# A change to a kernel

A Trainium2 kernel in Tile. Each change is traced through the code before it is run; then its result is given, and at the end why.

## The inputs

The reference program's inputs, by name, type and shape:

~~~text
L0_attn_x: float32 [4, 512, 256]
L0_attn_wq_codes: float32 [256, 2048]
L0_attn_wq_scales: float32 [8, 2048]
L0_attn_bq: float32 [2048]
L0_attn_wk_codes: float32 [256, 2048]
L0_attn_wk_scales: float32 [8, 2048]
L0_attn_bk: float32 [2048]
L0_attn_wv_codes: float32 [256, 2048]
L0_attn_wv_scales: float32 [8, 2048]
L0_attn_bv: float32 [2048]
L0_attn_wo_codes: float32 [2048, 256]
L0_attn_wo_scales: float32 [64, 256]
L0_attn_bo: float32 [256]
L0_ffn_router_w: float32 [64, 256]
L0_ffn_router_bias: float32 [64]
L0_ffn_gate_w: float32 [64, 64, 256]
L0_ffn_up_w: float32 [64, 64, 256]
L0_ffn_down_w: float32 [64, 256, 64]
L0_ffn_sh_gate_w: float32 [2, 256, 256]
L0_ffn_sh_up_w: float32 [2, 256, 256]
L0_ffn_sh_down_w: float32 [2, 256, 256]
~~~

## The kernel

This version passes the check below. Lines that stand in the diff are not repeated here, as marked.

~~~python
# ... lines 1 to 4 stand in the diff
from concourse.masks import make_identity
from concourse._compat import with_exitstack
F32 = mybir.dt.float32
FR = mybir.dt.float32r
BF = mybir.dt.bfloat16
U32 = mybir.dt.uint32
AF = mybir.ActivationFunctionType
ALU = mybir.AluOpType
AX = mybir.AxisListType
PSUM = bass.MemoryType.PSUM
DRAM = bass.MemoryType.DRAM
B, S, D = 4, 512, 256
H, HD = 16, 128
N = B * S
NT = N // 128
TB = S // 128
# ... lines 21 to 39 stand in the diff
        PE.matmul(o, lhsT=lh, rhs=rl, start=False, stop=False)
# ... lines 41 to 56 stand in the diff
    POOL.memset(mhalf, -0.5)
    ones = const.tile([128, 128], BF)
    POOL.memset(ones, 1.0)
    trif = const.tile([128, 128], F32)
    POOL.memset(trif, 1.0)
# ... lines 62 to 122 stand in the diff
                PE.matmul(lg3[:, i, :], lhsT=xf[:, c, i * 128:(i + 1) * 128], rhs=rw[:, c, :],
# ... lines 124 to 216 stand in the diff
        tk = pool.tile([128, G], F32, name="tk")
# ... lines 218 to 417 stand in the diff
    ins, args = {}, []
    for name, v in arrays.items():
        v = np.ascontiguousarray(v)
        ins[f"in_{name}"] = v
        args.append(nc.dram_tensor(f"in_{name}", v.shape, mybir.dt.from_np(v.dtype), kind="ExternalInput").ap())
    args.append(nc.dram_tensor("out_0", (B, S, D), F32, kind="ExternalOutput").ap())
    with tile.TileContext(nc) as tc:
        macaron_kernel(tc, *args)
    r = run_bass_kernel_spmd(nc, [ins], core_ids=[0])
    return r.results[0]["out_0"]
~~~

## The check

Each version is built for the chip and then run in the instruction-level simulator with its race detector on. The run must end, and the outputs must be finite and agree with the reference within bounds. A version can fail by a data race, a semaphore race, a deadlock, NaN or inf, wrong values, a read of memory that it has not written, or a refusal by the build. The simulator fills memory that was never written with NaN and refuses most reads of bytes that still belong to an earlier tile. Tile gives a tile its slot at its first write; tiles of one tag take their slots in the order in which the code first writes them, while other ready work may be reordered; a deadlock over slots is found when the kernel is built. The race detector takes semaphore waits and drains, with what follows from them, as order. Queue order serves between TensorE's matmuls and transposes, except in the row-tile case below; on another engine it does not order a compute instruction's write after an earlier compute instruction's read, whatever the distance. It also counts as data races, when nothing orders them, two engines on one PSUM bank and 32-partition quadrant, reads included; two matmuls from different row tiles of one tiling mode into one bank and quadrant; and two Pool instructions in which different Q7 cores both read or both write the same 16 partitions, the cores being counted from each operand's start partition. A wait on an engine's compute instruction covers its earlier compute instructions. Most reads of SBUF or PSUM bytes last written under another tensor's name are refused, padding included.

## Change 1, to the kernel above

~~~diff
--- before.py
+++ after.py
@@ -1,4 +1,5 @@
 from contextlib import ExitStack
+from itertools import cycle
 import concourse.bass as bass
 import concourse.tile as tile
 from concourse import mybir
@@ -21,19 +22,22 @@
 E, K, F, CAP = 64, 4, 64, 32
 G = E // 4
 NSLOT = E * CAP
+XW = D + 2 * E
 NEG = -3.0e38
 ISQ = 1.0 / (HD ** 0.5)
 EPS = 1e-5
+XB, HB, WB, PB, TBUF, SH2, WE1, WE2, NSA = 3, 1, 2, 5, 3, 2, 5, 8, 2
 @with_exitstack
-def macaron_kernel(ctx, tc, x_in, wc_in, ws_in, bqkv_in, rows_in, rw_in, gu_in, dn_in, sh_in, out):
+def macaron_kernel(ctx, tc, x_in, cqk_in, sqk_in, cvo_in, svo_in, bqkv_in, rows_in, rw_in, gu_in, dn_in, sh_in, out):
     nc = tc.nc
     PE, ACT, DVE, POOL = nc.tensor, nc.scalar, nc.vector, nc.gpsimd
     const = ctx.enter_context(tc.tile_pool(name="const", bufs=1))
     common = ctx.enter_context(tc.tile_pool(name="common", bufs=1))
     psum = ctx.enter_context(tc.tile_pool(name="psum", bufs=1, space=PSUM))
     dram = ctx.enter_context(tc.tile_pool(name="dram", bufs=1, space=DRAM))
-    def bank(tag, bufs):
-        t = psum.tile([128, 512], F32, name=tag, tag=tag, bufs=bufs)
+    NB = dict(pj=3, s=2, pt=2, av=1)
+    def bank(tag):
+        t = psum.tile([128, 512], F32, name=tag, tag=tag, bufs=NB[tag])
         return t
     def mm3(o, lh, ll, rh, rl, start, stop):
         PE.matmul(o, lhsT=lh, rhs=rh, start=start, stop=False)
@@ -41,16 +45,15 @@
         PE.matmul(o, lhsT=ll, rhs=rh, start=False, stop=stop)
     xs = const.tile([128, NT, D], F32)
     xv = x_in.rearrange("b (i p) d -> p (b i) d", p=128)
-    for b in range(B):
-        nc.sync.dma_start(xs[:, b * TB:(b + 1) * TB, :], xv[:, b * TB:(b + 1) * TB, :])
+    for t in range(TB):
+        (nc.sync if t % 2 == 0 else nc.scalar).dma_start(xs[:, t, :], xv[:, t, :])
     rw = const.tile([128, 2, E], F32)
-    nc.sync.dma_start(rw, rw_in)
+    nc.scalar.dma_start(rw, rw_in)
     rbias = const.tile([128, E], F32)
     nc.sync.dma_start(rbias, rows_in[0:1, 0:E].partition_broadcast(128))
-    obias = const.tile([128, D], F32)
-    nc.sync.dma_start(obias, rows_in[0:1, E:E + D].partition_broadcast(128))
     bqkv = const.tile([128, 3, H], F32)
     nc.sync.dma_start(bqkv, bqkv_in)
+    obias = const.tile([128, D], F32)
     ident = const.tile([128, 128], F32)
     make_identity(nc, ident)
     mhalf = const.tile([128, TB], F32)
@@ -62,61 +65,68 @@
     POOL.affine_select(out=trif, in_=trif, pattern=[[1, 128]], compare_op=ALU.is_gt, fill=0.0, base=0, channel_multiplier=-1)
     tri = const.tile([128, 128], BF)
     DVE.scalar_tensor_tensor(tri, ident, -64.0, trif, ALU.mult, ALU.add)
-    key0 = const.tile([128, TB, E], F32)
-    POOL.iota(key0, pattern=[[0, TB], [-CAP, E]], base=NSLOT - 64, channel_multiplier=0, allow_small_or_imprecise_dtypes=True)
-    ramp = const.tile([128, NT], F32)
-    POOL.iota(ramp, pattern=[[-128, NT]], base=N, channel_multiplier=-1, allow_small_or_imprecise_dtypes=True)
+    rampr = const.tile([E, S], F32)
+    POOL.iota(rampr, pattern=[[-1, S]], base=N, channel_multiplier=0, allow_small_or_imprecise_dtypes=True)
+    t4 = const.tile([128, NT], F32)
+    POOL.iota(t4, pattern=[[K * 128, NT]], base=0, channel_multiplier=K, allow_small_or_imprecise_dtypes=True)
+    before = const.tile([E, E], BF)
+    POOL.tensor_copy(before, trif[0:E, 0:E])
+    identb = const.tile([128, 128], BF)
+    POOL.tensor_copy(identb, ident)
     mask4 = const.tile([128, 4], F32)
-    POOL.memset(mask4, 0.5)
+    POOL.memset(mask4, 1.0)
     POOL.affine_select(out=mask4, in_=mask4, pattern=[[-32, 4]], compare_op=ALU.is_ge, fill=0.0, base=0, channel_multiplier=1)
     POOL.affine_select(out=mask4, in_=mask4, pattern=[[32, 4]], compare_op=ALU.is_ge, fill=0.0, base=31, channel_multiplier=-1)
-    zrow = const.tile([1, D + E], F32)
-    POOL.memset(zrow, 0.0)
+    zrow = const.tile([1, XW], F32)
+    POOL.memset(zrow[:, 0:D + E], 0.0)
+    POOL.memset(zrow[:, D + E:XW], float(N * K))
+    zero = const.tile([128, D], F32)
+    POOL.memset(zero, 0.0)
     shh = const.tile([128, 3072], FR)
     shl = const.tile([128, 3072], FR)
-    xw_d = [dram.tile([N + 1, D + E], F32, name=f"xw{f}") for f in range(2)]
-    y_d = [dram.tile([NSLOT + 1, D], F32, name=f"y{f}") for f in range(2)]
-    wq_d = dram.tile([8, 128, 2, 2048], F32)
-    for f in range(2):
-        nc.sync.dma_start(y_d[f][NSLOT:NSLOT + 1, :], zrow[:, 0:D])
-        nc.sync.dma_start(xw_d[f][N:N + 1, :], zrow)
-    rt = []
-    for f in range(2):
-        rt.append(dict(
-            slot=const.tile([128, NT, K], U32, name=f"slot{f}", tag="slot", bufs=2),
-            cnt=None,
-            top=None,
-        ))
-    def layernorm(b, tag):
+    xw_d = [dram.tile([N + 1, XW], F32, name=f"xw{f}") for f in range(2)]
+    z_d = [dram.tile([N * K, D], F32, name=f"z{f}") for f in range(2)]
+    wqk_d = dram.tile([H, 128, 1024], F32)
+    wvo_d = dram.tile([H // 2, 2, 128, 1024], F32)
+    rt = [dict(cnt=None, top=None) for f in range(2)]
+    nx = {}
+    def layernorm(b, key, ffn, tag="pj"):
         mv = common.tile([128, TB, 2], F32, name="mv", bufs=2)
+        rs = common.tile([128, TB], F32, name="rs", bufs=2)
+        rstd = common.tile([128, TB], F32, name="rstd", bufs=2)
         for i in range(TB):
             st = common.tile([128, 6], F32, name="st", bufs=2)
             DVE.bn_stats(st, xs[:, b * TB + i, :])
             DVE.bn_aggr(mv[:, i, :], st)
-        rs = common.tile([128, TB], F32, name="rs", bufs=2)
         DVE.tensor_scalar(rs, mv[:, :, 1], EPS, None, ALU.add)
-        rstd = common.tile([128, TB], F32, name="rstd", bufs=2)
         POOL.tensor_tensor(rstd, rs, mhalf, ALU.pow)
+        yield
         xn = common.tile([128, TB, D], F32, name="xn", bufs=1)
         for i in range(TB):
             DVE.tensor_scalar(xn[:, i, :], xs[:, b * TB + i, :], mv[:, i, 0:1], rstd[:, i:i + 1], ALU.subtract, ALU.mult)
-        xh = common.tile([128, 2, S], FR, name="xh", bufs=2)
-        xl = common.tile([128, 2, S], FR, name="xl", bufs=2)
-        xf = common.tile([128, 2, S], F32, name="xf", bufs=1) if tag == "ffn" else None
+        yield
+        xh = common.tile([128, 2, S], FR, name="xh", bufs=XB)
+        xl = common.tile([128, 2, S], FR, name="xl", bufs=XB)
+        xf = common.tile([128, 2, S], F32, name="xf", bufs=1) if ffn else None
         for c in range(2):
-            p = bank("pj", 2)
+            p = bank(tag)
             for i in range(TB):
                 PE.transpose(p[:, i * 128:(i + 1) * 128], xn[:, i, c * 128:(c + 1) * 128], ident)
-            if xf is not None:
+            if ffn:
                 ACT.copy(xf[:, c, :], p)
             ACT.copy(xh[:, c, :], p)
-            DVE.tensor_tensor(xl[:, c, :], p, xh[:, c, :].bitcast(F32), ALU.subtract)
-        return xn, xf, xh, xl
-    def routing(f, b, xn, xf):
+            if ffn:
+                POOL.tensor_tensor(xl[:, c, :], xf[:, c, :], xh[:, c, :].bitcast(F32), ALU.subtract)
+            else:
+                DVE.tensor_tensor(xl[:, c, :], p, xh[:, c, :].bitcast(F32), ALU.subtract)
+            yield
+        nx[key] = (xn, xf, xh, xl)
+    def routing(f, b, tag="pj"):
         R = rt[f]
+        xn, xf, _, _ = nx[f, b]
         nc.sync.dma_start(
             xw_d[f][b * S:(b + 1) * S, 0:D].rearrange("(i p) d -> p i d", p=128), xn)
-        lg = bank("pj", 2)
+        lg = bank(tag)
         lg3 = lg[:, 0:TB * E].rearrange("p (i e) -> p i e", e=E)
         for i in range(TB):
             for c in range(2):
@@ -124,93 +134,97 @@
                           start=c == 0, stop=c == 1)
         lb = common.tile([128, TB, E], F32, name="lb")
         DVE.tensor_tensor(lb, lg3, rbias[:, None, :].to_broadcast([128, TB, E]), ALU.add)
-        m8 = common.tile([128, TB, 8], F32, name="m8")
-        for i in range(TB):
-            DVE.max(m8[:, i, :], lb[:, i, :])
-        POOL.memset(m8[:, :, K:8], NEG)
-        mr = common.tile([128, TB, E], F32, name="mr")
-        for i in range(TB):
-            DVE.match_replace(mr[:, i, :], m8[:, i, :], lb[:, i, :], -3.3e38)
-        sel = common.tile([128, TB, E], BF, name="sel")
-        DVE.tensor_tensor(sel, lb, mr, ALU.not_equal)
         mx = common.tile([128, TB], F32, name="mx")
         DVE.tensor_reduce(mx, lg3, AX.X, ALU.max)
         ex = common.tile([128, TB, E], F32, name="ex")
         DVE.tensor_tensor(ex, lg3, mx[:, :, None].to_broadcast([128, TB, E]), ALU.subtract)
+        yield
+        m8 = common.tile([128, TB, 8], F32, name="m8")
+        for i in range(TB):
+            DVE.max(m8[:, i, :], lb[:, i, :])
+        POOL.memset(m8[:, :, K:8], NEG)
+        mr = common.tile([128, TB, E], F32, name="mr")
+        for i in range(TB):
+            DVE.match_replace(mr[:, i, :], m8[:, i, :], lb[:, i, :], -3.3e38)
+        sel = common.tile([128, TB, E], BF, name="sel")
+        DVE.tensor_tensor(sel, lb, mr, ALU.not_equal)
+        yield
+        tp = psum.tile([128, 1024], BF, name="selp", tag=tag, bufs=NB[tag])
+        for i in range(TB):
+            PE.transpose(tp[0:E, i * 128:(i + 1) * 128], sel[:, i, :], identb)
+        wk = common.tile([E, CAP + S], F32, name="wk")
+        if R["top"] is None:
+            POOL.memset(wk[:, 0:CAP], 0.0)
+        else:
+            DVE.tensor_copy(wk[:, 0:CAP], R["top"])
+        DVE.scalar_tensor_tensor(wk[:, CAP:CAP + S], rampr, float(-b * S), tp[0:E, 0:S], ALU.add, ALU.mult)
+        selt = common.tile([E, S], BF, name="selt")
+        ACT.copy(selt, tp[0:E, 0:S])
+        top = common.tile([E, CAP], F32, name="top", bufs=2)
+        for r in range(CAP // 8):
+            DVE.max(top[:, 8 * r:8 * r + 8], wk)
+            if r < CAP // 8 - 1:
+                DVE.match_replace(wk, top[:, 8 * r:8 * r + 8], wk, -1.0)
+        R["top"] = top
+        yield
+        wd = common.tile([128, TB, 2, E], F32, name="wd")
         ACT.activation(ex, ex, AF.Exp)
         DVE.tensor_tensor(ex, ex, sel, ALU.mult)
         sm = common.tile([128, TB], F32, name="sm")
         DVE.tensor_reduce(sm, ex, AX.X, ALU.add)
         rsm = common.tile([128, TB], F32, name="rsm")
         DVE.reciprocal(rsm, sm)
-        DVE.tensor_tensor(ex, ex, rsm[:, :, None].to_broadcast([128, TB, E]), ALU.mult)
+        DVE.scalar_tensor_tensor(wd[:, :, 0, :], ex, 0.5, rsm[:, :, None].to_broadcast([128, TB, E]), ALU.mult, ALU.mult)
+        kp = bank(tag)
+        kp3 = kp[:, 0:TB * E].rearrange("p (i e) -> p i e", e=E)
+        for i in range(TB):
+            PE.matmul(kp3[:, i, :], lhsT=selt[:, i * 128:(i + 1) * 128], rhs=before, start=True, stop=True)
+        DVE.tensor_tensor(wd[:, :, 1, :], kp3, t4[:, b * TB:(b + 1) * TB, None].to_broadcast([128, TB, E]), ALU.add)
         nc.sync.dma_start(
-            xw_d[f][b * S:(b + 1) * S, D:D + E].rearrange("(i p) e -> p i e", p=128), ex)
-        pre = common.tile([128, TB, E], BF, name="pre")
-        if R["cnt"] is None:
-            POOL.memset(pre[:, 0, :], 0.0)
-        else:
-            DVE.tensor_copy(pre[:, 0, :], R["cnt"])
-        for i in range(1, TB):
-            DVE.tensor_tensor(pre[:, i, :], pre[:, i - 1, :], sel[:, i - 1, :], ALU.add)
-        cnt = common.tile([128, E], BF, name="cnt", bufs=2)
-        DVE.tensor_tensor(cnt, pre[:, TB - 1, :], sel[:, TB - 1, :], ALU.add)
-        R["cnt"] = cnt
-        rk = bank("pj", 2)
-        rk3 = rk[:, 0:TB * E].rearrange("p (i e) -> p i e", e=E)
-        PE.matmul(rk[:, 0:TB * E], lhsT=tri, rhs=sel.rearrange("p i e -> p (i e)"), start=True, stop=False)
-        PE.matmul(rk[:, 0:TB * E], lhsT=ones, rhs=pre.rearrange("p i e -> p (i e)"), start=False, stop=True)
-        ky = common.tile([128, TB, E], F32, name="ky")
-        DVE.tensor_tensor(ky, key0, rk3, ALU.subtract)
-        DVE.scalar_tensor_tensor(ky, rk3, -32.5, ky, ALU.is_lt, ALU.mult)
-        k8 = common.tile([128, TB, 8], F32, name="k8")
-        for i in range(TB):
-            DVE.max(k8[:, i, :], ky[:, i, :])
-        DVE.tensor_scalar(R["slot"][:, b * TB:(b + 1) * TB, :], k8[:, :, 0:K], -1.0, float(NSLOT), ALU.mult, ALU.add)
-        kt = common.tile([128, TB, E], F32, name="kt")
-        DVE.tensor_tensor(kt, sel, ramp[:, b * TB:(b + 1) * TB, None].to_broadcast([128, TB, E]), ALU.mult)
-        tp = bank("pj", 2)
-        for i in range(TB):
-            PE.transpose(tp[0:E, i * 128:(i + 1) * 128], kt[:, i, :], ident)
-        wk = common.tile([E, CAP + S], F32, name="wk")
-        if R["top"] is None:
-            POOL.memset(wk[:, 0:CAP], 0.0)
-        else:
-            DVE.tensor_copy(wk[:, 0:CAP], R["top"])
-        ACT.copy(wk[:, CAP:CAP + S], tp[0:E, :])
-        top = common.tile([E, CAP], F32, name="top", bufs=2)
-        for r in range(CAP // 8):
-            DVE.max(top[:, 8 * r:8 * r + 8], wk)
-            if r < CAP // 8 - 1:
-                DVE.match_replace(wk, top[:, 8 * r:8 * r + 8], wk, -1.0)
-        R["top"] = top
-    def shared_ffn(b, xh, xl):
-        hh = common.tile([128, 4, S], FR, name="hh")
-        hl = common.tile([128, 4, S], FR, name="hl")
-        for fc in range(4):
-            gp = bank("s", 2)
-            up = bank("pt", 2)
-            for o, base in ((gp, 0), (up, 1024)):
-                for c in range(2):
-                    sl = slice(base + c * 512 + fc * 128, base + c * 512 + fc * 128 + 128)
-                    mm3(o, shh[:, sl], shl[:, sl], xh[:, c, :], xl[:, c, :], c == 0, c == 1)
-            sg = common.tile([128, S], F32, name="sg", bufs=2)
-            ACT.activation(sg, gp, AF.Silu)
-            hf = common.tile([128, S], F32, name="hf", bufs=2)
-            DVE.tensor_tensor(hf, sg, up, ALU.mult)
-            ACT.copy(hh[:, fc, :], hf)
-            DVE.tensor_tensor(hl[:, fc, :], hf, hh[:, fc, :].bitcast(F32), ALU.subtract)
-        for i in range(TB):
-            op = bank("o", 1)
+            xw_d[f][b * S:(b + 1) * S, D:XW].rearrange("(i p) e -> p i e", p=128),
+            wd.rearrange("p i u e -> p i (u e)"))
+        yield
+    HS = S // 2
+    def shared_ffn(f, b, tags=("pj",)):
+        _, _, xh, xl = nx[f, b]
+        tg = cycle(tags)
+        for half in range(2):
+            ts_ = slice(half * HS, half * HS + HS)
+            hh = common.tile([128, 4, HS], FR, name="hh", bufs=HB)
+            hl = common.tile([128, 4, HS], FR, name="hl", bufs=HB)
             for fc in range(4):
-                sl = slice(i * 128, (i + 1) * 128)
-                ws = slice(2048 + fc * 256, 2048 + fc * 256 + 256)
-                mm3(op[:, 0:D], hh[:, fc, sl], hl[:, fc, sl], shh[:, ws], shl[:, ws], fc == 0, fc == 3)
-            xt = xs[:, b * TB + i, :]
-            DVE.scalar_tensor_tensor(xt, op[:, 0:D], 0.5, xt, ALU.mult, ALU.add)
-    def experts(f, pool):
+                gp = bank(next(tg))
+                for base in (0, 1):
+                    o = gp[:, base * HS:base * HS + HS]
+                    for c in range(2):
+                        sl = slice(base * 1024 + c * 512 + fc * 128, base * 1024 + c * 512 + fc * 128 + 128)
+                        mm3(o, shh[:, sl], shl[:, sl], xh[:, c, ts_], xl[:, c, ts_], c == 0, c == 1)
+                sg = common.tile([128, HS], F32, name="sg", bufs=2)
+                ACT.activation(sg, gp[:, 0:HS], AF.Silu)
+                hf = common.tile([128, HS], F32, name="hf", bufs=2)
+                DVE.tensor_tensor(hf, sg, gp[:, HS:2 * HS], ALU.mult)
+                ACT.copy(hh[:, fc, :], hf)
+                POOL.tensor_tensor(hl[:, fc, :], hf, hh[:, fc, :].bitcast(F32), ALU.subtract)
+                yield
+            op = bank(next(tg))
+            for i in range(2):
+                for fc in range(4):
+                    sl = slice(i * 128, (i + 1) * 128)
+                    ws = slice(2048 + fc * 256, 2048 + fc * 256 + 256)
+                    mm3(op[:, i * D:i * D + D], hh[:, fc, sl], hl[:, fc, sl], shh[:, ws], shl[:, ws], fc == 0, fc == 3)
+            t0 = b * TB + half * 2
+            xt = xs[:, t0:t0 + 2, :]
+            DVE.scalar_tensor_tensor(xt, op.rearrange("p (i d) -> p i d", i=2), 0.5, xt, ALU.mult, ALU.add)
+            yield
+    def clear(f):
+        for q in range(4):
+            nc.sync.dma_start(
+                z_d[f][q * N:(q + 1) * N, :].rearrange("(p r) d -> p r d", p=128),
+                zero[:, None, :].to_broadcast([128, N // 128, D]))
+            yield
+    def experts(f, pool, wbufs):
         R = rt[f]
-        tp = bank("pj", 2)
+        tp = bank("pt")
         PE.transpose(tp[0:CAP, 0:E], R["top"], ident[0:E, 0:E])
         tki = pool.tile([128, G], U32, name="tki")
         tv = tp[0:CAP, 0:E].rearrange("c (g j) -> c j g", j=4)
@@ -218,200 +232,386 @@
         for j in range(4):
             DVE.tensor_scalar(tk[32 * j:32 * j + 32, :], tv[:, j, :], 0.0, -1.0, ALU.max, ALU.mult)
         DVE.tensor_scalar(tki, tk, float(N), None, ALU.add)
-        for g in range(G):
-            wgu = pool.tile([128, 2, 4, 2 * F], F32, name="wgu", bufs=3)
+        scat = []
+        T = {}
+        yield
+        def take(g):
+            wgu = pool.tile([128, 2, 4, 2 * F], F32, name="wgu", bufs=wbufs)
             nc.sync.dma_start(wgu, gu_in[g])
-            wdn = pool.tile([64, 4, D], F32, name="wdn", bufs=3)
-            nc.sync.dma_start(wdn, dn_in[g])
-            xg = pool.tile([128, D + E], F32, name="xg", bufs=4)
+            if g % 2 == 0:
+                wdn = pool.tile([128, 4, D], F32, name="wdn", bufs=(wbufs + 1) // 2)
+                nc.sync.dma_start(wdn, dn_in[g // 2])
+                T["dn"] = wdn
+            wdn = T["dn"]
+            xg = pool.tile([128, XW], F32, name="xg", bufs=5)
             POOL.indirect_dma_start(out=xg, out_offset=None, in_=xw_d[f],
                                     in_offset=bass.IndirectOffsetOnAxis(ap=tki[:, g:g + 1], axis=0))
-            ws4 = pool.tile([128, 4], F32, name="ws4", bufs=2)
-            DVE.tensor_tensor(ws4, xg[:, D + 4 * g:D + 4 * g + 4], mask4, ALU.mult)
-            wsl = pool.tile([128, 1], F32, name="wsl", bufs=4)
-            DVE.tensor_reduce(wsl, ws4, AX.X, ALU.add)
-            tp = bank("pj", 2)
+            T[g] = [wgu, wdn, xg]
+        def turn(g):
+            xg = T[g][2]
+            tp = bank("pt")
             for c in range(2):
                 PE.transpose(tp[:, c * 128:(c + 1) * 128], xg[:, c * 128:(c + 1) * 128], ident)
-            xgt = pool.tile([128, 2, 128], F32, name="xgt", bufs=2)
+            xgt = pool.tile([128, 2, 128], F32, name="xgt", bufs=3)
             ACT.copy(xgt.rearrange("p c s -> p (c s)"), tp[:, 0:256])
-            gu = bank("s", 2)
+            wp = pool.tile([128, 2, 4], F32, name="wp", bufs=2)
+            xv_ = xg[:, D:XW].rearrange("p (u e) -> p u e", u=2)[:, :, 4 * g:4 * g + 4]
+            DVE.tensor_tensor(wp, xv_, mask4[:, None, :].to_broadcast([128, 2, 4]), ALU.mult)
+            wsl = pool.tile([128, 2], F32, name="wsl", bufs=5)
+            DVE.tensor_reduce(wsl, wp, AX.X, ALU.add)
+            dst = pool.tile([128, 1], U32, name="dst", bufs=5)
+            DVE.tensor_copy(dst, wsl[:, 1:2])
+            T[g] += [xgt, wsl, dst]
+        def widen(g):
+            wgu, _, _, xgt = T[g][:4]
+            gu = bank("s")
             for c in range(2):
                 for j in range(4):
                     PE.matmul(gu[32 * j:32 * j + 32, 0:2 * F], lhsT=xgt[:, c, 32 * j:32 * j + 32],
                               rhs=wgu[:, c, j, :], start=c == 0, stop=c == 1)
             sg = pool.tile([128, F], F32, name="esg", bufs=2)
             ACT.activation(sg, gu[:, 0:F], AF.Silu)
-            h = pool.tile([128, F], F32, name="eh", bufs=2)
-            DVE.tensor_tensor(h, sg, gu[:, F:2 * F], ALU.mult)
-            hp = bank("av", 1)
-            PE.transpose(hp[0:64, 0:128], h, ident)
-            ht = pool.tile([64, 128], F32, name="eht", bufs=2)
-            ACT.copy(ht, hp[0:64, 0:128])
-            yp = bank("pt", 2)
+            if g % 2 == 0:
+                T["h", g // 2] = pool.tile([128, 2, F], F32, name="eh", bufs=2)
+            DVE.tensor_tensor(T["h", g // 2][:, g % 2, :], sg, gu[:, F:2 * F], ALU.mult)
+        def narrow(g):
+            _, wdn, _, _, wsl, dst = T.pop(g)
+            hb = slice(64 * (g % 2), 64 * (g % 2) + 64)
+            if g % 2 == 0:
+                hp = bank("av")
+                PE.transpose(hp[:, 0:128], T.pop(("h", g // 2)).rearrange("p u f -> p (u f)"), ident)
+                ht = pool.tile([128, 128], F32, name="eht", bufs=2)
+                ACT.copy(ht, hp[:, 0:128])
+                T["ht"] = ht
+            ht = T["ht"]
+            yp = bank("pt")
             for j in range(4):
-                PE.matmul(yp[32 * j:32 * j + 32, 0:D], lhsT=ht[:, 32 * j:32 * j + 32], rhs=wdn[:, j, :],
+                PE.matmul(yp[32 * j:32 * j + 32, 0:D], lhsT=ht[hb, 32 * j:32 * j + 32], rhs=wdn[hb, j, :],
                           start=True, stop=True)
-            ys = pool.tile([128, D], F32, name="ys", bufs=3)
-            DVE.tensor_scalar(ys, yp[:, 0:D], wsl, None, ALU.mult)
-            nc.sync.dma_start(y_d[f][g * 128:(g + 1) * 128, :], ys)
-    def combine(f, b, pool, store):
-        R = rt[f]
+            ys = pool.tile([128, D], F32, name="ys", bufs=4)
+            DVE.tensor_scalar(ys, yp[:, 0:D], wsl[:, 0:1], None, ALU.mult)
+            ins = POOL.indirect_dma_start(out=z_d[f], out_offset=bass.IndirectOffsetOnAxis(ap=dst, axis=0),
+                                          in_=ys, in_offset=None, bounds_check=N * K - 1, oob_is_err=False).ins
+            for p in scat:
+                tc.declare_no_dep(ins, p, reason="every result has a row of its own")
+            scat.append(ins)
+        for g in range(G + 5):
+            for lag, fn in ((0, take), (2, turn), (3, widen), (5, narrow)):
+                if 0 <= g - lag < G:
+                    fn(g - lag)
+            yield
+    def combine(f, b, pool, tag, bufs, store):
         for i in range(TB):
             t = b * TB + i
-            gy = pool.tile([128, K, D], F32, name="gy", bufs=3)
+            gz = pool.tile([128, K, D], F32, name="gz", tag=tag, bufs=bufs)
+            nc.sync.dma_start(gz, z_d[f][t * 128 * K:(t + 1) * 128 * K, :].rearrange("(p k) d -> p k d", k=K))
             for k in range(K):
-                POOL.indirect_dma_start(out=gy[:, k, :], out_offset=None, in_=y_d[f],
-                                        in_offset=bass.IndirectOffsetOnAxis(ap=R["slot"][:, t, k:k + 1], axis=0))
-            for k in range(K):
-                DVE.tensor_tensor(xs[:, t, :], xs[:, t, :], gy[:, k, :], ALU.add)
+                DVE.tensor_tensor(xs[:, t, :], xs[:, t, :], gz[:, k, :], ALU.add)
             if store:
                 nc.sync.dma_start(out[b, i * 128:(i + 1) * 128, :], xs[:, t, :])
-    with ExitStack() as c1:
-        p1 = c1.enter_context(tc.tile_pool(name="ffn1", bufs=1))
-        pw = c1.enter_context(tc.tile_pool(name="prep", bufs=1))
-        shf = pw.tile([128, 3072], F32, name="shf")
-        nc.sync.dma_start(shf, sh_in)
-        ACT.copy(shh, shf)
-        DVE.tensor_tensor(shl, shf, shh.bitcast(F32), ALU.subtract)
-        for b in range(B):
-            xn, xf, xh, xl = layernorm(b, "ffn")
-            routing(0, b, xn, xf)
-            shared_ffn(b, xh, xl)
-        experts(0, p1)
-        bvb = pw.tile([128, H, 128], F32, name="bvb")
-        DVE.tensor_copy(bvb, bqkv[:, 2, :, None].to_broadcast([128, H, 128]))
-        bp = bank("o", 1)
-        for pr in range(8):
-            wc = pw.tile([128, 2048], F32, name="wc")
-            nc.scalar.dma_start(wc, wc_in[pr])
-            ws = pw.tile([128, 2048], F32, name="wsc")
-            for q in range(4):
-                nc.scalar.dma_start(ws[32 * q:32 * q + 32, :], ws_in[pr, q:q + 1, :].partition_broadcast(32))
-            POOL.tensor_tensor(wc, wc, ws, ALU.mult)
-            hl = pw.tile([128, 2, 2048], FR, name="whl")
-            ACT.copy(hl[:, 0, :], wc)
-            DVE.tensor_tensor(hl[:, 1, :], wc, hl[:, 0, :].bitcast(F32), ALU.subtract)
-            nc.scalar.dma_start(wq_d[pr], hl.bitcast(F32))
-            for h in range(2):
-                PE.matmul(bp[:, 0:D], lhsT=bvb[:, 2 * pr + h, :], rhs=wc[:, 1536 + h * 256:1536 + h * 256 + 256],
-                          start=pr == 0 and h == 0, stop=pr == 7 and h == 1)
+            yield
+    st_ = {}
+    def product(codes, scales, factor=None):
+        wc = common.tile([128, 512], F32, name="wc", bufs=2)
+        nc.sync.dma_start(wc, codes)
+        ws = common.tile([128, 512], F32, name="wsc", bufs=2)
+        for q in range(4):
+            nc.sync.dma_start(ws[32 * q:32 * q + 32, :], scales[q:q + 1, :].partition_broadcast(32))
+        if factor is not None:
+            POOL.tensor_scalar(ws[:, 0:256], ws[:, 0:256], factor, None, ALU.mult)
+        POOL.tensor_tensor(wc, wc, ws, ALU.mult)
+        return wc
+    def split(w, hi, lo):
+        ACT.copy(hi, w)
+        POOL.tensor_tensor(lo, w, hi.bitcast(F32), ALU.subtract)
+    def head_weights(b, h):
+        wqk = common.tile([128, 2, 2, 256], FR, name="wqk", bufs=2)
+        flat = wqk.rearrange("p m u f -> p (m u f)").bitcast(F32)
+        if b == 0:
+            wc = product(cqk_in[h], sqk_in[h], ISQ)
+            split(wc.rearrange("p (m f) -> p m f", m=2), wqk[:, :, 0, :], wqk[:, :, 1, :])
+            nc.sync.dma_start(wqk_d[h], flat)
+        else:
+            nc.sync.dma_start(flat, wqk_d[h])
+        st_[b, h, "w"] = wqk
+        st_[b, h, "qk"] = [None, None]
+    def pair_weights(b, pr):
+        t = []
+        for m, name in ((0, "wv"), (1, "wo")):
+            w = common.tile([128, 2, 2, 256], FR, name=name, bufs=2)
+            flat = w.rearrange("p u c f -> p (u c f)").bitcast(F32)
+            if b == 0:
+                wc = product(cvo_in[pr, m], svo_in[pr, m])
+                split(wc, w[:, 0].rearrange("p c f -> p (c f)"), w[:, 1].rearrange("p c f -> p (c f)"))
+                nc.sync.dma_start(wvo_d[pr, m], flat)
+                if m == 1:
+                    st_[pr, "wo"] = wc
+            else:
+                nc.sync.dma_start(flat, wvo_d[pr, m])
+            t.append(w)
+        st_[b, pr] = t
+    def bias_out(pr):
+        wc = st_.pop((pr, "wo"))
+        bp = bank("pj")
+        for h in range(2):
+            bvb = common.tile([128, 128], F32, name="bvb", bufs=2)
+            DVE.tensor_copy(bvb, bqkv[:, 2, 2 * pr + h:2 * pr + h + 1].to_broadcast([128, 128]))
+            PE.matmul(bp[:, 0:D], lhsT=bvb, rhs=wc[:, h * 256:h * 256 + 256], start=h == 0, stop=h == 1)
         DVE.tensor_tensor(obias, obias, bp[:, 0:D], ALU.add)
-        for b in range(B):
-            combine(0, b, p1, False)
-    with ExitStack() as c2:
-        at = c2.enter_context(tc.tile_pool(name="attn", bufs=1))
-        for b in range(B):
-            _, _, xh, xl = layernorm(b, "attn")
-            DVE.tensor_tensor(xs[:, b * TB:(b + 1) * TB, :], xs[:, b * TB:(b + 1) * TB, :],
-                              obias[:, None, :].to_broadcast([128, TB, D]), ALU.add)
-            for pr in range(8):
-                wv_ = wq_d[pr].rearrange("p u (m c f) -> p u m c f", m=4, c=2)
-                wvt = at.tile([128, 2, 2, 256], FR, name="wvt", bufs=2)
-                nc.sync.dma_start(wvt.bitcast(F32), wv_[:, :, 2, :, :])
-                vh = at.tile([128, TB, 256], FR, name="vh", bufs=2)
-                vl = at.tile([128, TB, 256], FR, name="vl", bufs=2)
-                for i2 in range(TB // 2):
-                    p = bank("pj", 2)
-                    for i in range(2):
-                        sl = slice((2 * i2 + i) * 128, (2 * i2 + i + 1) * 128)
-                        for c in range(2):
-                            mm3(p[:, i * 256:(i + 1) * 256], xh[:, c, sl], xl[:, c, sl],
-                                wvt[:, 0, c, :], wvt[:, 1, c, :], c == 0, c == 1)
-                    vs = slice(2 * i2, 2 * i2 + 2)
-                    ACT.copy(vh[:, vs, :], p.rearrange("p (i f) -> p i f", i=2))
-                    DVE.tensor_tensor(vl[:, vs, :], p.rearrange("p (i f) -> p i f", i=2), vh[:, vs, :].bitcast(F32), ALU.subtract)
-                for hh_ in range(2):
-                    h = 2 * pr + hh_
-                    hs = slice(hh_ * 128, hh_ * 128 + 128)
-                    wqk = at.tile([128, 2, 2, 2, 128], FR, name="wqk", bufs=2)
-                    for m in range(2):
-                        for u in range(2):
-                            nc.sync.dma_start(wqk[:, u, m].bitcast(F32), wv_[:, u, m, :, hs])
-                    wo = at.tile([128, 2, 256], FR, name="wo", bufs=2)
-                    nc.sync.dma_start(wo.bitcast(F32), wv_[:, :, 3, hh_, :])
-                    qk = []
-                    for m in range(2):
-                        p = bank("pj", 2)
-                        for c in range(2):
-                            mm3(p, wqk[:, 0, m, c, :], wqk[:, 1, m, c, :], xh[:, c, :], xl[:, c, :], c == 0, c == 1)
-                        th = at.tile([128, S], FR, name=f"qkh{m}", bufs=2)
-                        tl = at.tile([128, S], FR, name=f"qkl{m}", bufs=2)
-                        bias = bqkv[:, m, h:h + 1]
-                        ACT.activation(th, p, AF.Identity, bias=bias)
-                        DVE.scalar_tensor_tensor(tl, p, bias, th.bitcast(F32), ALU.add, ALU.subtract)
-                        qk.append((th, tl))
-                    (qh, ql), (kh, kl) = qk
-                    sums = at.tile([128, TB], F32, name="sums", bufs=2)
-                    ps_ = []
-                    for i in range(TB):
-                        sl = slice(i * 128, (i + 1) * 128)
-                        sp = bank("s", 2)
-                        mm3(sp, qh[:, sl], ql[:, sl], kh, kl, True, True)
-                        nm = at.tile([128, 1], F32, name="nm", bufs=4)
-                        DVE.tensor_reduce(nm, sp, AX.X, ALU.max)
-                        nm2 = at.tile([128, 1], F32, name="nm2", bufs=4)
-                        DVE.tensor_scalar(nm2, nm, -ISQ, None, ALU.mult)
-                        p = at.tile([128, S], F32, name="p", bufs=5)
-                        ACT.activation(p, sp, AF.Exp, bias=nm2, scale=ISQ, accum_out=sums[:, i:i + 1])
-                        ps_.append(p)
-                    rec = at.tile([128, TB], F32, name="rec", bufs=2)
-                    DVE.reciprocal(rec, sums)
-                    av = bank("av", 1)
-                    for kc in range(TB):
-                        pt = bank("pt", 2)
-                        for i in range(TB):
-                            PE.transpose(pt[:, i * 128:(i + 1) * 128], ps_[i][:, kc * 128:(kc + 1) * 128], ident)
-                        th = at.tile([128, S], FR, name="pth", bufs=3)
-                        tl = at.tile([128, S], FR, name="ptl", bufs=3)
-                        ACT.copy(th, pt)
-                        DVE.tensor_tensor(tl, pt, th.bitcast(F32), ALU.subtract)
-                        mm3(av, vh[:, kc, hs], vl[:, kc, hs], th, tl, kc == 0, kc == TB - 1)
-                    ah = at.tile([128, S], FR, name="ah", bufs=2)
-                    al = at.tile([128, S], FR, name="al", bufs=2)
-                    ACT.copy(ah, av)
-                    DVE.tensor_tensor(al, av, ah.bitcast(F32), ALU.subtract)
-                    for i in range(TB):
-                        sl = slice(i * 128, (i + 1) * 128)
-                        if i % 2 == 0:
-                            op = bank("o", 1)
-                        os_ = op[:, (i % 2) * 256:(i % 2) * 256 + 256]
-                        mm3(os_, ah[:, sl], al[:, sl], wo[:, 0, :], wo[:, 1, :], True, True)
-                        xt = xs[:, b * TB + i, :]
-                        DVE.scalar_tensor_tensor(xt, os_, rec[:, i:i + 1], xt, ALU.mult, ALU.add)
-            xn, xf, xh, xl = layernorm(b, "ffn")
-            routing(1, b, xn, xf)
-            shared_ffn(b, xh, xl)
+    def project_v(b, pr, i2):
+        _, _, xh, xl = nx["a", b]
+        wv = st_[b, pr][0]
+        if i2 == 0:
+            st_[b, pr] += [at.tile([128, TB, 256], FR, name=nm_, bufs=2) for nm_ in ("vh", "vl")]
+        vh, vl = st_[b, pr][2:4]
+        p = bank("pj")
+        for i in range(2):
+            sl = slice((2 * i2 + i) * 128, (2 * i2 + i + 1) * 128)
+            for c in range(2):
+                mm3(p[:, i * 256:(i + 1) * 256], xh[:, c, sl], xl[:, c, sl],
+                    wv[:, 0, c, :], wv[:, 1, c, :], c == 0, c == 1)
+        vs = slice(2 * i2, 2 * i2 + 2)
+        p3 = p.rearrange("p (i f) -> p i f", i=2)
+        ACT.copy(vh[:, vs, :], p3)
+        DVE.tensor_tensor(vl[:, vs, :], p3, vh[:, vs, :].bitcast(F32), ALU.subtract)
+    def project_qk(b, h, m, at):
+        _, _, xh, xl = nx["a", b]
+        wqk = st_[b, h, "w"]
+        p = bank("pj")
+        for c in range(2):
+            cs = slice(c * 128, c * 128 + 128)
+            mm3(p, wqk[:, m, 0, cs], wqk[:, m, 1, cs], xh[:, c, :], xl[:, c, :], c == 0, c == 1)
+        th = at.tile([128, S], FR, name=f"qkh{m}", bufs=2)
+        tl = at.tile([128, S], FR, name=f"qkl{m}", bufs=2)
+        bias = bqkv[:, m, h:h + 1]
+        ACT.activation(th, p, AF.Identity, bias=bias)
+        DVE.scalar_tensor_tensor(tl, p, bias, th.bitcast(F32), ALU.add, ALU.subtract)
+        st_[b, h, "qk"][m] = (th, tl)
+    def scores(u, j, at):
+        b, h, hf_ = u
+        (qh, ql), (kh, kl) = st_[b, h, "qk"]
+        if j == 0:
+            st_[u] = dict(p=[], sums=at.tile([128, 2], F32, name="sums", bufs=4),
+                          rec=at.tile([128, 2], F32, name="rec", bufs=4))
+        i = 2 * hf_ + j
+        sl = slice(i * 128, (i + 1) * 128)
+        sp = bank("s")
+        mm3(sp, qh[:, sl], ql[:, sl], kh, kl, True, True)
+        nm = at.tile([128, 1], F32, name="nm", bufs=4)
+        DVE.tensor_reduce(nm, sp, AX.X, ALU.max, negate=True)
+        p = at.tile([128, S], F32, name="p", bufs=PB)
+        ACT.activation(p, sp, AF.Exp, bias=nm, accum_out=st_[u]["sums"][:, j:j + 1])
+        st_[u]["p"].append(p)
+    def turn_p(u, j, at):
+        t = st_[u]
+        pt = bank("pt")
+        for c in range(2):
+            for i in range(2):
+                kc = 2 * j + c
+                PE.transpose(pt[:, c * 256 + i * 128:c * 256 + (i + 1) * 128],
+                             t["p"][i][:, kc * 128:(kc + 1) * 128], ident)
+        th = at.tile([128, 2, 256], FR, name="pth", bufs=TBUF)
+        tl = at.tile([128, 2, 256], FR, name="ptl", bufs=TBUF)
+        pt3 = pt.rearrange("p (c q) -> p c q", c=2)
+        ACT.copy(th, pt3)
+        DVE.tensor_tensor(tl, pt3, th.bitcast(F32), ALU.subtract)
+        t["pt", j] = (th, tl)
+        if j == 1:
+            DVE.reciprocal(t["rec"], t["sums"])
+    def attend(u, j, at):
+        b, h, hf_ = u
+        t = st_[u]
+        hs = slice((h % 2) * 128, (h % 2) * 128 + 128)
+        _, _, vh, vl = st_[b, h // 2]
+        th, tl = t["pt", j]
+        if j == 0:
+            t["av"] = bank("av")[:, 0:256]
+        for c in range(2):
+            kc = 2 * j + c
+            mm3(t["av"], vh[:, kc, hs], vl[:, kc, hs], th[:, c, :], tl[:, c, :], kc == 0, kc == TB - 1)
+        if j == 1:
+            ah = at.tile([128, 256], FR, name="ah", bufs=2)
+            al = at.tile([128, 256], FR, name="al", bufs=2)
+            ACT.copy(ah, t["av"])
+            DVE.tensor_tensor(al, t["av"], ah.bitcast(F32), ALU.subtract)
+            t["a"] = (ah, al)
+    def project_out(u, j):
+        b, h, hf_ = u
+        t = st_[u]
+        ah, al = t["a"]
+        wo = st_[b, h // 2][1]
+        sl = slice(j * 128, (j + 1) * 128)
+        op = bank("pj")[:, 0:D]
+        mm3(op, ah[:, sl], al[:, sl], wo[:, 0, h % 2, :], wo[:, 1, h % 2, :], True, True)
+        xt = xs[:, b * TB + 2 * hf_ + j, :]
+        DVE.scalar_tensor_tensor(xt, op, t["rec"][:, j:j + 1], xt, ALU.mult, ALU.add)
+        if j == 1:
+            del st_[u]
+    def chain(*gens):
+        for g_ in gens:
+            yield from g_
+    def run(*gens):
+        for g_ in gens:
+            for _ in g_:
+                pass
+    def out_bias(b):
+        xb = xs[:, b * TB:(b + 1) * TB, :]
+        DVE.tensor_tensor(xb, xb, obias[:, None, :].to_broadcast([128, TB, D]), ALU.add)
+        yield
+    def lazy(fn, *args):
+        yield from fn(*args)
+    def weave(*gens):
+        todo = sorted((((k + 0.5) / n, q) for q, (_, n) in enumerate(gens) for k in range(n)))
+        for _, q in todo:
+            next(gens[q][0], None)
+            yield
+        for g_, _ in gens:
+            yield from g_
+    c1 = ExitStack()
+    p1 = c1.enter_context(tc.tile_pool(name="ffn1", bufs=1))
+    shf = []
+    for m in range(3):
+        t = p1.tile([128, 1024], F32, name="shf", tag="wl", bufs=3)
+        nc.sync.dma_start(t, sh_in[:, m * 1024:(m + 1) * 1024])
+        shf.append(t)
+        if m == 0:
+            nc.sync.dma_start(xs[:, TB:2 * TB, :], xv[:, TB:2 * TB, :])
+    for b in range(2, B):
+        nc.sync.dma_start(xs[:, b * TB:(b + 1) * TB, :], xv[:, b * TB:(b + 1) * TB, :])
+    nc.sync.dma_start(obias, rows_in[0:1, E:E + D].partition_broadcast(128))
+    for f in range(2):
+        nc.sync.dma_start(xw_d[f][N:N + 1, :], zrow)
+    def split_shared():
+        for m in range(3):
+            ms = slice(m * 1024, (m + 1) * 1024)
+            ACT.copy(shh[:, ms], shf[m])
+            POOL.tensor_tensor(shl[:, ms], shf[m], shh[:, ms].bitcast(F32), ALU.subtract)
+            yield
+    run(layernorm(0, (0, 0), True, "pt"), split_shared(), routing(0, 0, "s"))
+    POOL.tensor_scalar(bqkv[:, 0, :], bqkv[:, 0, :], ISQ, None, ALU.mult)
+    main = chain(*[lazy(fn, *a_) for b in range(1, B)
+                   for fn, a_ in ((layernorm, (b, (0, b), True, "pt")), (routing, (0, b, "s")))])
+    run(weave((main, 8 * (B - 1)), (chain(*[lazy(shared_ffn, 0, b, ("pj", "av", "pj")) for b in range(NSA)]), 10 * NSA),
+              (clear(0), 4)))
+    run(weave((experts(0, p1, WE1), G + 6), (chain(*[lazy(shared_ffn, 0, b, ("pj",)) for b in range(NSA, B)]), 10 * (B - NSA))))
+    run(combine(0, 0, p1, "wgu", WE1, False))
+    head_weights(0, 0)
+    pair_weights(0, 0)
+    c1.close()
+    c2 = ExitStack()
+    at = c2.enter_context(tc.tile_pool(name="attn", bufs=1))
+    heads = [(b, h) for b in range(B) for h in range(H)]
+    bg = []
+    def nsteps(first, last, gen, steps):
+        bg.append([first, last, gen, steps, 0])
+    for b in range(B):
+        nsteps(max(16 * b, 16) - 1, max(16 * b, 16), lazy(out_bias, b), 1)
+    nsteps(0, 9, chain(*[lazy(combine, 0, b, common, "gz", 1, False) for b in range(1, B)]), 12)
+    nsteps(20, 30, lazy(clear, 1), 4)
+    for b in range(1, B):
+        nsteps(16 * b - 6, 16 * b - 3, lazy(layernorm, b, ("a", b), False), 4)
+    for b in range(B - 1):
+        e0 = 16 * (b + 1) + 2
+        gens = [lazy(layernorm, b, (1, b), True), lazy(routing, 1, b)]
+        n = 8
+        if b < SH2:
+            gens.append(lazy(shared_ffn, 1, b))
+            n += 10
+        nsteps(e0, e0 + 12, chain(*gens), n)
+    def advance(it, frac):
+        for e in bg:
+            first, last, gen, steps, done = e
+            if it < first:
+                continue
+            want = steps + 1 if it >= last else int((it + frac - first) / (last - first) * steps)
+            while e[4] < want:
+                e[4] += 1
+                try:
+                    next(gen)
+                except StopIteration:
+                    e[4] = 10 ** 9
+    run(layernorm(0, ("a", 0), False, "pt"))
+    L = len(heads)
+    units = [(b, h, q) for b, h in heads for q in range(2)]
+    def ahead(n, s_):
+        if n >= L:
+            return
+        b, h = heads[n]
+        if s_ == 0:
+            if n > 0:
+                head_weights(b, h)
+                if h % 2 == 0:
+                    pair_weights(b, h // 2)
+        if h % 2 == 0:
+            if s_ < 2:
+                project_qk(b, h, s_, at)
+            else:
+                project_v(b, h // 2, s_ - 2)
+        elif s_ % 2 == 0:
+            project_qk(b, h, s_ // 2, at)
+        if b == 0 and h % 2 == 1 and s_ == 1:
+            bias_out(h // 2)
+    for s_ in range(4):
+        ahead(0, s_)
+    M = len(units)
+    with tc.manual_schedule(engines={mybir.EngineType.PE}):
+        for n in range(M + 3):
+            for j in range(2):
+                if n < M:
+                    scores(units[n], j, at)
+                if 0 <= n - 1 < M:
+                    turn_p(units[n - 1], j, at)
+                ahead(n // 2 + 1, 2 * (n % 2) + j)
+                q = n - 1 if j == 1 else n - 2
+                if 0 <= q < M:
+                    attend(units[q], 1 - j, at)
+                q = n - 2 if j == 1 else n - 3
+                if 0 <= q < M:
+                    project_out(units[q], 1 - j)
+                advance(n // 2, (2 * (n % 2) + j) / 4)
+    for e in bg:
+        run(e[2])
+    c2.close()
     with ExitStack() as c3:
         p3 = c3.enter_context(tc.tile_pool(name="ffn2", bufs=1))
-        experts(1, p3)
+        run(layernorm(B - 1, (1, B - 1), True, "pt"), routing(1, B - 1, "s"))
+        run(experts(1, p3, WE2))
+        for b in range(SH2, B):
+            run(shared_ffn(1, b, ("pj",)))
         for b in range(B):
-            combine(1, b, p3, True)
+            run(combine(1, b, p3, "wgu", WE2, True))
 def kernel(**inputs):
     import numpy as np
     import concourse.bacc as bacc
     from concourse.bass_utils import run_bass_kernel_spmd
     a = {k: np.asarray(v) for k, v in inputs.items()}
+    def heads(w):
+        return w.reshape(2, -1, 8, 2, 128).transpose(2, 1, 3, 0, 4).reshape(8, -1, 512)
     def pairs(w):
-        return w.reshape(2, -1, 8, 256).transpose(2, 1, 0, 3)
-    codes = [pairs(a[f"L0_attn_w{m}_codes"]) for m in "qkv"]
-    codes.append(a["L0_attn_wo_codes"].reshape(8, 2, 128, 256).transpose(0, 2, 1, 3))
-    scales = [pairs(a[f"L0_attn_w{m}_scales"]) for m in "qkv"]
-    scales.append(a["L0_attn_wo_scales"].reshape(8, 2, 4, 256).transpose(0, 2, 1, 3))
+        return w.reshape(2, -1, 8, 256).transpose(2, 1, 0, 3).reshape(8, -1, 512)
+    def rows2(w):
+        return w.reshape(8, 2, -1, 256).transpose(0, 2, 1, 3).reshape(8, -1, 512)
+    def both(x, y):
+        return np.stack([x, y], axis=1)
+    def by_head(x, y):
+        t = both(x, y)
+        t = t.reshape(8, 2, -1, 2, 256).transpose(0, 3, 2, 1, 4)
+        return t.reshape(16, -1, 512)
+    qk = [by_head(*[heads(a[f"L0_attn_w{m}_{k}"]) for m in "qk"]) for k in ("codes", "scales")]
+    vo = [both(pairs(a[f"L0_attn_wv_{k}"]), rows2(a[f"L0_attn_wo_{k}"])) for k in ("codes", "scales")]
     bq = np.stack([a[f"L0_attn_b{m}"].reshape(H, HD).T for m in "qkv"], axis=1)
     rows = np.concatenate([a["L0_ffn_router_bias"], a["L0_attn_bo"]])[None, :]
     rw = a["L0_ffn_router_w"].T.reshape(2, 128, E).transpose(1, 0, 2)
     gu = np.stack([a["L0_ffn_gate_w"], a["L0_ffn_up_w"]], axis=1)
     gu = gu.reshape(G, 4, 2, F, 2, 128).transpose(0, 5, 4, 1, 2, 3).reshape(G, 128, 2, 4, 2 * F)
-    dn = a["L0_ffn_down_w"].reshape(G, 4, D, F).transpose(0, 3, 1, 2)
+    dn = a["L0_ffn_down_w"].reshape(G // 2, 2, 4, D, F).transpose(0, 1, 4, 2, 3).reshape(G // 2, 128, 4, D)
     def dmaj(w):
         return w.reshape(512, D).T.reshape(2, 128, 512).transpose(1, 0, 2).reshape(128, 1024)
     shd = a["L0_ffn_sh_down_w"].transpose(0, 2, 1).reshape(4, 128, D).transpose(1, 0, 2).reshape(128, 1024)
     sh = np.concatenate([dmaj(a["L0_ffn_sh_gate_w"]), dmaj(a["L0_ffn_sh_up_w"]), shd], axis=1)
     arrays = dict(
         x=a["L0_attn_x"],
-        wc=np.concatenate(codes, axis=2).reshape(8, 128, 2048),
-        ws=np.concatenate(scales, axis=2).reshape(8, 4, 2048),
+        cqk=qk[0], sqk=qk[1], cvo=vo[0], svo=vo[1],
         bqkv=bq, rows=rows, rw=rw, gu=gu, dn=dn, sh=sh,
     )
     nc = bacc.Bacc("TRN2", target_bir_lowering=False, num_devices=1)
~~~

### Trace

1. The hunks, in order.
- Head: `cycle` import, `XW = 384`, buffer counts; new inputs cqk/sqk/cvo/svo; `bank(tag)` with pj=3, s=2, pt=2, av=1.
- Loads: batch 0 of `xs` split over two queues; `obias` loaded late.
- Constants: `rampr`, `t4`, `before`, `identb`, `zero`; `zrow` widened; `z_d`, `wqk_d`, `wvo_d` replace `y_d`, `wq_d`.
- `layernorm`, `routing` and `shared_ffn` become generators; routing counts ranks through `before`.
- `experts`: pipeline with lags 0, 2, 3, 5, then scatter into `z_d` with `declare_no_dep`; `combine` reads rows directly.
- Attention: split into stages, with PE in manual order and background work.
- Host: new weight layouts.

2. PSUM: 3+2+2+1 = 8 banks. `selp` is 1024 bf16, which is 2 KiB, one bank.

3. SBUF, bytes per partition, with small tiles rounded to 32.
- const: 16384 (`xs`) + 24576 (`shh`, `shl`) + 8640 (the rest) = 49600.
- common: `xn`, `xh`, `xl`, `xf` 32768; routing 9216; `hh`, `hl` 8192; `sg`, `hf` 4096; `wc`, `wsc` 8192; `wqk` 8192; `wv`, `wo` 16384; `bvb` 1024; `gz` 4096; small 352. Sum 92512.
- ffn2: `wgu` 8×4096 = 32768, `wdn` 4×4096 = 16384, `xg` 7680, `xgt` 3072, `esg`, `eh`, `eht` 2560, `ys` 4096, small 512. Sum 67072.
- Total 209184, against about 208 KiB (the Trainium skill, SBUF, gives about 208 KiB usable). Spare about 3,600. All fit.

4. Routing values. `trif` is 1 where column > partition, so `before[e',e]` = 1 for e' < e, and `kp` counts selected experts below e: 0 to 3 where e itself is selected. `t4` is 512i + 4p = 4·token. Row = 4·token + rank. `combine` reads `t*128*K` onward as "(p k)", the same row. `rampr` plus `-b*S` gives N − token; `tki` = N − top = token, or N for an empty slot. Row N carries weight 0 and row number 8192, above `bounds_check=8191`, so it is skipped. `mask4` rose to 1.0, but `wd` carries 0.5. Dropped tokens keep the zeros of `clear`, whose four quarters of 2048 rows cover all 8192. Values agree.

5. Is `tp` read by two engines at once? `DVE.scalar_tensor_tensor(wk...)` and `ACT.copy(selt, tp[0:E, 0:S])` read one bank and quadrant with no data dependence. Tile serializes same-bank accesses of two engines within a tensor, so a wait is emitted.

6. Operand legality. The moved subtractions on Pool read `xf`/`xh`, `hf`/`hh`, `shf`/`shh` and `wc`/`hi`, all SBUF; the non-ffn `layernorm`, which reads PSUM, stays on DVE. The sel transpose is bf16 in, bf16 out. Every 32-row `ws` block is written before `ws[:, 0:256]` is scaled.

7. Row tiles in `narrow`. Even g uses rows 0–63 of `ht` and `wdn`, odd g rows 64–127, both with outputs at 32j. Could two row tiles meet in one `pt` bank? Consecutive `yp` tiles are separate tiles. If one reuses the slot, its first write follows the release of the earlier tile, whose reader `DVE.tensor_scalar(ys, yp...)` waited for the earlier matmuls. A semaphore path orders them.

8. Expert slots. At trip i: take(i), turn(i−2), widen(i−3), narrow(i−5). `wgu` live: 4 of 5. `wsl`/`dst`: 4 of 5. `eh`: narrow(g) runs at g+5 after widen(g+1) at g+4; two live. `wdn` with 3 slots: at i = 6 the pair 3 load needs the slot of pair 0, whose last reader narrow(1) is later in the same trip. Is that a cycle? narrow(1) needs `ht`, pair 0 and a `pt` bank; none depends on pair 3, and the gathers do not either. The load simply waits. At i = 20 (narrow 15) all takes have ended.

9. Scatters without mutual order. Rows are 4·token + rank, distinct among real entries, and fillers are skipped, so no bytes are shared. The first scatter waits for `clear`, and later ones likely issue after that wait. Whether `combine` waits for every scatter rests on the builder keeping all the writers; the printed lines show nothing removing that edge, since `declare_no_dep(ins, p)` names scatter pairs only.

10. `xh` with 3 buffers. The sequence is (0,0..3), a0, a1, (1,0), a2, (1,1), a3, (1,2), (1,3). Fourth: `layernorm(3)` allocates at main step 18 of 24 (0.77), while shared (0,0) ends at 9.5/20 = 0.475. a1 needs (0,2), done with the experts. a2 at about head 28 needs a0, projected by 15. (1,1) from 34 needs a1, projected by 30. a3 at 44 needs (1,0), whose shared part ends at 30. (1,2) from 50 needs a2, done by 46. (1,3) needs (1,1), done by 46. All close. `xn`: (1,0) is stored by about 22, before a2 starts at 26.

11. Attention, PE in code order.
- `p`: two of unit n−1 and two of n, out of 5.
- `av`: attend(q,1) at n = q+2, j=0, comes before attend(q+1,0) at j=1.
- `qkh`: head 4 is written from n = 6; head 2 is scored at n = 4 and 5.
- `vh`: pair 2 at n = 7; attend(unit 3,1) at n = 5.
- `wo`: pair 2 is requested at n = 6, j = 0, before `project_out(units[3], 1)` reads pair 0 in the same trip. Does anything that project_out needs wait for pair 2? `project_qk(4,0)`, ahead of it on PE, uses `wqk`, made from an earlier `wc`. Its own `pj` bank is one of three, freed by the evacuation of a tile older than that projection, and `ah` came from n = 5. No cycle.
- `wc`: the `wo` product is held from `ahead(2k,0)` to `bias_out` at `ahead(2k+1,1)`, and one `head_weights` product falls between; two live of 2.

12. Background timing. `combine(0,1..3)` ends by iteration 9 and a1 starts at 10. `bias_out(7)` falls at iteration 14, `out_bias(0)` and `(1)` at 15–16, after a1 has read `xs`. Project_out of head 15 ends at n = 34, iteration 17; layernorm (1,0) starts at 18. `want = steps + 1` at the last iteration runs the line that fills `nx`.

13. Host layouts. `by_head` gives (pair, head in pair, row, m, c f), so `ws[:, 0:256]` is q, which takes ISQ; the q bias is scaled too, and Exp drops its scale. `dn` packs two groups over 128 rows, matching `hb`.

14. Weighing. No definite fault. The riskiest new access is the unordered scatter into `z_d`, closed by the distinct rows from `DVE.tensor_tensor(wd[:, :, 1, :], kp3, t4...)` and `bounds_check`; next are the `wo` and `wdn` slots, which wait without a cycle. The forecast is a pass.

Verdict before the run: it passes the check (chance of passing: 69 in 100).

### Result

The version passed the check.

## Why change 1 passed

A near version produced NaN or inf:

~~~text
NonfiniteError: av_1229 has 8192 nan elements, 50%
~~~

From that version to this one:

~~~diff
--- before.py
+++ after.py
@@ -273,6 +273,6 @@
             ACT.activation(sg, gu[:, 0:F], AF.Silu)
             if g % 2 == 0:
-                T["h"] = pool.tile([128, 2, F], F32, name="eh", bufs=2)
-            DVE.tensor_tensor(T["h"][:, g % 2, :], sg, gu[:, F:2 * F], ALU.mult)
+                T["h", g // 2] = pool.tile([128, 2, F], F32, name="eh", bufs=2)
+            DVE.tensor_tensor(T["h", g // 2][:, g % 2, :], sg, gu[:, F:2 * F], ALU.mult)
         def narrow(g):
             _, wdn, _, _, wsl, dst = T.pop(g)
@@ -280,5 +280,5 @@
             if g % 2 == 0:
                 hp = bank("av")
-                PE.transpose(hp[:, 0:128], T["h"].rearrange("p u f -> p (u f)"), ident)
+                PE.transpose(hp[:, 0:128], T.pop(("h", g // 2)).rearrange("p u f -> p (u f)"), ident)
                 ht = pool.tile([128, 128], F32, name="eht", bufs=2)
                 ACT.copy(ht, hp[:, 0:128])
~~~

The place that breaks most easily is the pairing of hidden tiles in `experts`. Each trip calls `(0, take), (2, turn), (3, widen), (5, narrow)` in that order. For even g, `narrow(g)` runs at trip g+5, and in that same trip `widen(g+2)` runs first and allocates the next pair's `eh`.

In the near version both used `T["h"]`. At trip 5 `widen(2)` replaced pair 0's tile with pair 1's, and `narrow(0)` then transposed pair 1. Only its half `g % 2 == 0` was written; `widen(3)` fills the other half at trip 6. The transpose turns the unwritten 64 columns into partitions 64 to 127 of `hp`: 64 × 128 = 8192 of 16384 values, the "8192 nan elements, 50%" on an `av` tile. The message does not name the writer, but tag and count fit exactly.

Here `T["h", g // 2]` keeps each pair under its own key, and `T.pop(("h", g // 2))` takes the pair that `widen(g)` and `widen(g+1)` have filled, at trips g+3 and g+4. `bufs=2` covers the two live pairs; `widen(g+4)` at trip g+7 needs a slot whose transpose was issued at g+5. The rule comes from the code's order and from the check: the simulator fills memory that was never written with NaN.

The trace in hindsight. Step 8 came nearest: it set `narrow(g)` at g+5 after `widen(g+1)` at g+4 and counted two live pairs. It did not say of `eh` that `widen(g+2)` comes earlier in the same trip, nor did it mention the key that keeps the pairs apart, so the near fault's cause was only half closed; step 14 named the scatter and the `wo` and `wdn` slots as riskiest.

One number is off: step 3's "about 62.8 KB" for ffn1 recounts to 62976 bytes, which changes nothing.

Step 9 rested on the builder keeping every scatter as a writer for `combine`; the simulator pass shows no failure there, and no run on a chip is shown. The slot waits of steps 8 and 11 are settled: the build found no cycle.

To carry over. When a loop becomes a lagged pipeline, list the calls of one trip in order and check that each value handed on by name in a Python dictionary is still the intended tile when its reader runs; a slot count alone does not show that.
